# A change to a kernel

A Trainium2 kernel in raw Bass. Each change is traced through the code before it is run; then its result is given, and at the end why.

## The inputs

From the reference program:

~~~python
kernel_name = 'mk_decoder_postln_d1_seqx_r4_97d4a1'
~~~

The reference program's inputs, by name, type and shape:

~~~text
x: float32 [32, 128, 1024]
ctx_4096: float32 [32, 128, 1024]
L0_attn_wq: float32 [1024, 1024]
L0_attn_wk: float32 [256, 1024]
L0_attn_wv: float32 [256, 1024]
L0_attn_wo: float32 [1024, 1024]
L0_xattn_weight: float32 [128, 128, 3]
L0_ffn_A: float32 [8, 16, 1024]
L0_ffn_B: float32 [8, 1024, 16]
L0_ffn_Wr: float32 [8, 1024]
L0_ffn_br: float32 [8]
~~~

## The kernel

This version passes the check below. Parts that the changes do not touch are left out, as marked.

~~~python
from contextlib import ExitStack
import numpy as np
import concourse.bass as bass
from concourse import mybir
F32 = mybir.dt.float32
F32R = mybir.dt.float32r
ALU = mybir.AluOpType
ACT = mybir.ActivationFunctionType
AX = mybir.AxisListType
B, S, D = 32, 128, 1024
P = 128
KT = D // P
HEADS, KVH, DH = 32, 8, 32
NU = 2
NI = KVH // NU
NJ = HEADS // KVH
NC = NU * NJ
HALF = DH // 2
BANK = 512
KV = KVH * DH
NG = 3
SLOTS = NG * KT
R, H = 16, 8
HR = H * R
LOWW = HR + H
FFN_SCALE = float(H) * 2.0
LN_EPS = 1e-5
COS_EPS = 1e-8
MASKED = 1e30
TAPS = 3
CB = D // P
SIM_PAD = 16
SIM_TABLE = (0, 0, 1, 2, 2)
SB = 32
QB = S // SB
RUNS = [(-(-S * m // TAPS), S * (m + 1) // TAPS) for m in range(TAPS)]
EDGES = [RUNS[m][1] for m in range(TAPS - 1)]
assert [SIM_TABLE[2 * e + k] for e in range(2) for k in range(TAPS)] == \
    [(TAPS * c + k) // S for c in EDGES for k in range(TAPS)]
def after(t, per, k):
    return t * per + k
def arrivals(t, par):
    return (t - par) * (16 // 2) + 16
def wait(eng, sem, count):
    if isinstance(count, int) and count <= 0:
        return
    eng.wait_ge(sem, count)
def valid(t):
    return not isinstance(t, int) or 0 <= t < B
def at_step(t, n):
    return isinstance(t, int) and t == n
def steps(eng, step, first, last, lead, tail):
    lo, hi = first + lead, last - tail + 1
    assert lo % 2 == 0 and hi % 2 == 0
    for t in range(first, lo):
        step(t, t % 2)
    with eng.Fori(lo // 2, hi // 2) as i:
        step(i * 2, 0)
        step(i * 2 + 1, 1)
    for t in range(hi, last + 1):
        step(t, t % 2)
def later_weights(weights):
    lo = weights[:, NG * KT * BANK:2 * NG * KT * BANK]
    both = weights[:].rearrange("p (l m) -> p l m", l=2)
    rest = KT * D + D
    return (both[:, :, 0:KT * D].rearrange("p l (t n) -> p l t n", t=KT),
            both[:, :, KT * D:rest],
            lo[:, rest:rest + 2 * TAPS * P].rearrange("p (l n) -> p l n", l=2))
def build(nc, xT, x, ctx_in, wqkv, wo, wx, wa, wb, br, rope, mask, ident, out):
    ot_dram = nc.dram_tensor("ot_scratch", [B, P, D], F32, kind="Internal").ap()
    cs_dram = nc.dram_tensor("cs_scratch", [B, 2, D], F32, kind="Internal").ap()
    sim_dram = nc.dram_tensor("sim_scratch", [B, len(SIM_TABLE), D + SIM_PAD], F32, kind="Internal").ap()
    with ExitStack() as both:
        weights = both.enter_context(nc.sbuf_tensor("weights", [P, 2 * NG * KT * BANK], F32R))
        raw = both.enter_context(nc.sbuf_tensor("raw", [P, 2, D], F32))
        halves = both.enter_context(nc.sbuf_tensor("halves", [P, 2, 2, KT, S], F32R))
        wo_ps = [both.enter_context(nc.psum_tensor(f"wo_ps{n}", [P, BANK], F32)) for n in range(2)]
        xn0 = both.enter_context(nc.sbuf_tensor("xn0", [P, D], F32))
        kept = both.enter_context(nc.sbuf_tensor("kept", [P, D // 4 + BANK], F32))
        handoff = (
            xn0, [both.enter_context(nc.semaphore(f"xn_in{n}")) for n in range(2)],
            [both.enter_context(nc.semaphore(f"o_in{n}")) for n in range(2)],
            both.enter_context(nc.semaphore("o_hi")),
            both.enter_context(nc.semaphore("o_lo")),
            both.enter_context(nc.semaphore("wo_done")),
            [both.enter_context(nc.semaphore(f"ot_out{n}")) for n in range(NU)],
            both.enter_context(nc.semaphore("ot_read")),
            both.enter_context(nc.semaphore("sim_made")),
            both.enter_context(nc.semaphore("sim_out")),
            both.enter_context(nc.semaphore("added0")),
            both.enter_context(nc.semaphore("counted0")),
            both.enter_context(nc.sbuf_tensor("y0", [P, D], F32)),
            both.enter_context(nc.sbuf_tensor("stats0", [P, 2, 6], F32)),
            both.enter_context(nc.sbuf_tensor("xn1", [P, D], F32)),
            (kept[:, 0:D // 4], kept[:, D // 4:]))
        with ExitStack() as ctx:
            part1(nc, ctx, weights, raw, halves, wo_ps, handoff, xT, ctx_in, wqkv, wo, wx, wb,
                  rope, mask, ident, x, ot_dram, cs_dram, sim_dram)
        with ExitStack() as ctx:
            part2(nc, ctx, weights, raw, halves, wo_ps, handoff, x, wa, br, ident, ot_dram, sim_dram, out)
def part1(nc, ctx, weights, raw, halves, wo_ps, handoff, xT, ctx_in, wqkv, wo, wx, wb,
          rope, mask, ident, x, ot_dram, cs_dram, sim_dram):
    def sb(name, shape, dt=F32):
        return ctx.enter_context(nc.sbuf_tensor(name, shape, dt))
    def ps(name):
        return ctx.enter_context(nc.psum_tensor(name, [P, BANK], F32))
    def sem(name):
        return ctx.enter_context(nc.semaphore(name))
    w_sb = weights[:].rearrange("p (l g t n) -> p l g t n", l=2, g=NG, t=KT)
    xraw = raw[:].rearrange("p a (t s) -> p a t s", t=KT)
    xs = halves
    (xn0, xn_in, o_in, o_hi, o_lo, wo_done, ot_out, ot_read, sim_made, sim_out,
     added0, counted0, y0, stats0, xn1, kept) = handoff
    rope_t = sb("rope_t", [P, 2, 2, 1, DH])
    mask_t = sb("mask_t", [P, S])
    id_t = sb("id_t", [P, P])
    zero = sb("zero", [P, 1])
    rot1 = sb("rot1", [P, 2, BANK])
    rot2 = y0[:].rearrange("p (r n) -> p r n", r=2)
    qn = (xn0[:, BANK:D], xn0[:, 0:BANK])
    kx = [rot1[:, r, KV:BANK] for r in range(2)]
    v_new = sb("v_new", [P, 2, KV])
    v_t = sb("v_t", [P, 2, KV])
    qt = sb("qt", [P, NU, BANK])
    kt = sb("kt", [P, 2, KV])
    sm = sb("sm", [P, 2, BANK])
    smin = sb("smin", [P, 2, NI])
    pexp = sb("pexp", [P, 2, BANK])
    psum_row = sb("psum_row", [P, 2, NI])
    prec = sb("prec", [P, 2, NI])
    pn = sb("pn", [P, 2, BANK])
    blocks = sb("blocks", [P, NU, QB, NJ, NI, SB])
    pt = sb("pt", [P, NU, QB, NJ, NI, SB])
    ot = sb("ot", [P, NU, BANK])
    ctx_t = sb("ctx_t", [P, (CB + 1) * S])
    sq = xn1
    nb = sb("nb", [P, D])
    csum = sb("csum", [P, 2, CB])
    qkv_ps = wo_ps
    s_ps = [ps(f"s_ps{i}") for i in range(NI)]
    turn_ps = ps("turn_ps")
    pv_ps = ps("pv_ps")
    consts_in = sem("consts_in")
    w_in = [sem(f"w_in{n}") for n in range(8)]
    w_hi = sem("w_hi")
    w_lo = sem("w_lo")
    set_up = sem("set_up")
    x_in = [sem("x_in0"), sem("x_in1")]
    c_in = sem("c_in")
    x_hi = sem("x_hi")
    x_lo = sem("x_lo")
    qkv_done = sem("qkv_done")
    rope_read = sem("rope_read")
    roped = sem("roped")
    k_turned = sem("k_turned")
    kt_in = sem("kt_in")
    q_turned = sem("q_turned")
    qt_in = sem("qt_in")
    scored = sem("scored")
    masked = sem("masked")
    expd = sem("expd")
    inverted = sem("inverted")
    scaled = sem("scaled")
    v_in = sem("v_in")
    turned = sem("turned")
    p_in = [sem(f"p_in{u}") for u in range(NU)]
    pv_done = sem("pv_done")
    sq_done = sem("sq_done")
    nb_done = sem("nb_done")
    summed = sem("summed")
    cs_out = sem("cs_out")
    held = sem("held")
    later_in = [sem(f"later_in{n}") for n in range(3)]
    later_hi = sem("later_hi")
    later_lo = [sem("later_lo_dve"), sem("later_lo_pool")]
    cs_in = sem("cs_in")
    cs_edge = sem("cs_edge")
    root = sem("root")
    cos_step = sem("cos_step")
    LAST = B + 1
    LEAD, TAIL = 4, 4
    PERIOD = SLOTS // NC
    AHEAD = 4
    BEHIND = 2
    MOVES = 16 * QB * (QB + 1) // 2
    STAGES = 8
    WARM = 3
    WK = 2
    GP = KT // WK
    PIECES = NG * GP
    HD = D // 2
    block = ctx.enter_context(nc.Block())
    def stage(n):
        u, i = divmod(n % 4, NI // WK)
        home = (blocks, pt)[n % STAGES // 4]
        return home[:, u, i * 2:(i + 1) * 2].rearrange("p k j i q -> p k (j i q)")
    def w_piece(n, part):
        return w_sb[:, part, n // GP, (n % GP) * WK:(n % GP + 1) * WK, :]
    wo_sb, wb_sb, wx_sb = later_weights(weights)
    LATER = KT + 2
    BY_POOL = (1, 3, 5, 8, 9)
    landing = [raw[:, 1], ctx_t[:, 0:D], raw[:, 0]]
    def lands(n):
        return n % 3 if n < KT + 1 else 1
    def later_parts(n):
        src = landing[lands(n)]
        if n < KT:
            return [(src, wo_sb[:, 0, n], wo_sb[:, 1, n])]
        if n == KT + 1:
            return [(src, wb_sb[:, 0], wb_sb[:, 1])]
        return [(src[:, 0:TAPS * P], wx_sb[:, 0], wx_sb[:, 1])]
    def later_done(eng, n):
        by = n in BY_POOL
        wait(eng, later_lo[by], sum((m in BY_POOL) == by for m in range(n + 1)))
    QD = D // 4
    sqs, nbs, norm = nb[:, 0:QD + 1], nb[:, QD + 1:2 * QD + 1], nb[:, 2 * QD + 1:3 * QD + 2]
    own = rot1[:, 0, 0:QD]
    own_out = sem("own_out")
    right, ot_last = kept
    @block.sync
    def _(sp):
        def load_x(t, par):
            wait(sp, x_lo, after(t - 2, 2, 2))
            sp.dma_start(xraw[:, par], xT[t]).then_inc(x_in[par], 16)
        def load_ctx(t):
            wait(sp, sq_done, after(t - 1, 1, 1))
            wait(sp, nb_done, after(t - 1, 2, 2))
            first = ctx_in[t, 0, 0:1]
            sp.dma_start(ctx_t[:], bass.AP(tensor=first.tensor, offset=first.offset,
                                           ap=[[CB * S, P], [1, (CB + 1) * S]])).then_inc(c_in, 16)
        def move_v(t, par):
            wait(sp, pv_done, after(t - 2, NU, NU))
            wait(sp, rope_read, after(t, NG, 1))
            sp.dma_start(v_t[:, par], v_new[:, par]).then_inc(v_in, 16)
        def move_p(a, u):
            if at_step(a, 0):
                sp.wait_ge(set_up, 3)
            wait(sp, turned, after(a, NC, NJ * (u + 1)))
            if u == 1:
                wait(sp, pv_done, after(a - 1, NU, NU))
            for qb in range(QB):
                if at_step(a, B - 1) and u == 1 and qb == QB - 1:
                    continue
                for kb in range(qb + 1):
                    sp.dma_start(pt[kb * SB:(kb + 1) * SB, u, qb], blocks[qb * SB:(qb + 1) * SB, u, kb]
                                 ).then_inc(p_in[u], 16)
        def store_first_half(b):
            wait(sp, ot_read, after(b, NU, 1))
            sp.dma_start(ot_dram[b, :, 0:BANK], ot[:, 0]).then_inc(ot_out[0], 16)
        def store_later_half(b):
            wait(sp, ot_read, after(b, NU, 2))
            sp.dma_start(ot_dram[b, :, BANK:D], ot[:, 1]).then_inc(ot_out[1], 16)
        def load_later(n):
# ... lines 254 to 258 left out
            elif n == 2:
                wait(sp, o_lo, 2)
            else:
                later_done(sp, max(m for m in range(n) if lands(m) == lands(n)))
            dst, arrived = landing[lands(n)], later_in[lands(n)]
            if n < KT:
                sp.dma_start(dst, wo[:, n, :]).then_inc(arrived, 16)
            elif n == KT + 1:
                sp.dma_start(dst, wb).then_inc(arrived, 16)
            else:
                sp.dma_start(dst[:, 0:TAPS * P], wx).then_inc(arrived, 16)
        def load_o(t):
            wait(sp, x_lo, 2 * (B - 1 + t))
            if t == 1:
                later_done(sp, KT - 2)
            for u in range(NU):
                wait(sp, ot_out[u], after(t, 16, 16))
            sp.dma_start(raw[:, t], ot_dram[t]).then_inc(o_in[t], 16)
        def load_third_o():
            later_done(sp, KT)
            for u in range(NU):
                wait(sp, ot_out[u], after(2, 16, 16))
            sp.dma_start(raw[:, 0], ot_dram[2]).then_inc(o_in[0], 16)
        def load_sums():
            sums = cs_dram[0, 0, 0:1]
            sp.wait_ge(cs_out, 16 * B)
            sp.wait_ge(summed, B)
            for dst, at, width in ((sqs, 0, QD + 1), (nbs, D, QD)):
                sp.dma_start(dst, bass.AP(tensor=sums.tensor, offset=sums.offset + at,
                                          ap=[[2 * D, B], [QD, 4], [1, width]])).then_inc(cs_in, 16)
        def store_zeros():
            sp.wait_ge(set_up, 1)
            for row in range(2):
                sp.dma_start(sim_dram[:, row, 0:1], zero[0:B, :],
                             allow_slow_non_contiguous=True).then_inc(sim_out, 16)
        def store_sims():
            sp.wait_ge(sim_made, 1)
            sp.dma_start(sim_row(sim_dram, 2, 0), own).then_inc(own_out, 16)
            sp.wait_ge(sim_made, 2)
            for n, shift in ((0, 1), (1, 1), (3, 0), (4, 0)):
                sp.dma_start(sim_row(sim_dram, n, shift), right).then_inc(sim_out, 16)
        sp.dma_start(xraw[:, 0], xT[0]).then_inc(x_in[0], 16)
        for n in range(PIECES):
            wait(sp, w_lo, n - STAGES + 1)
            sp.dma_start(stage(n), wqkv[n // GP, :, (n % GP) * WK:(n % GP + 1) * WK, :]).then_inc(w_in[n % STAGES], 16)
            if n == GP + 1:
                sp.dma_start(rope_t[:], rope).then_inc(consts_in, 16)
                sp.dma_start(mask_t[:], mask).then_inc(consts_in, 16)
                sp.dma_start(id_t[:], ident).then_inc(consts_in, 16)
        load_x(1, 1)
        load_ctx(0)
        load_x(2, 0)
        store_zeros()
        def step(t, par):
            a, b, c = t - 1, t - 2, t - 3
            if valid(t + 1):
                if not at_step(t, 0) and not at_step(t, 1) and not at_step(t, 2):
                    load_x(t + 1, 1 - par)
                load_ctx(t + 1)
            if at_step(t, B - 2):
                load_o(0)
            if at_step(t, B - 1):
                load_later(1)
            if at_step(t, B):
                load_sums()
                load_later(5)
                load_later(6)
            if valid(a):
                move_v(a, 1 - par)
            if valid(b):
                move_p(b, 1)
            if valid(c) and not at_step(t, LAST):
                store_later_half(c)
            if at_step(t, LAST):
                store_first_half(b)
                store_sims()
            if at_step(t, B):
                load_later(7)
                load_later(8)
                load_o(1)
                wait(sp, q_turned, NU * B)
                sp.dma_start(xn0[:], x[0]).then_inc(xn_in[0], 16)
                sp.wait_ge(sq_done, B)
                sp.dma_start(xn1[:], x[1]).then_inc(xn_in[1], 16)
            if valid(a):
                wait(sp, pv_done, after(a - 1, NU, 1))
            if at_step(t, 1):
                load_x(3, 1)
            if valid(t):
                wait(sp, sq_done, after(t, 1, 1))
                wait(sp, summed, after(t, 1, 1))
                sums = cs_dram[t, 0, 0:1]
                sp.dma_start(bass.AP(tensor=sums.tensor, offset=sums.offset, ap=[[CB, P], [D, 2], [1, CB]]),
                             csum[:]).then_inc(cs_out, 16)
            if at_step(t, B - 1):
                load_later(2)
                load_later(3)
            if valid(a):
                move_p(a, 0)
            if at_step(t, B):
                load_later(9)
                load_third_o()
            if at_step(t, B - 2):
                load_later(0)
            if valid(b) and not at_step(t, LAST):
                store_first_half(b)
            if at_step(t, B):
                store_later_half(b)
            if at_step(t, B - 1):
                load_later(4)
        steps(sp, step, 0, LAST, LEAD, TAIL)
        sp.wait_ge(ot_out[0], 16 * B)
        sp.wait_ge(ot_out[1], 16 * (B - 1))
        sp.wait_ge(own_out, 16)
    @block.tensor
    def _(pe):
        def project(t, par, g, k):
            if g == 0 and k == 0:
                wait(pe, x_lo, after(t, 2, 2))
            if k == 0:
                wait(pe, rope_read, after(t, NG, g - 1))
            if isinstance(t, int) and t == 0 and k % WK == 0:
                pe.wait_ge(w_lo, g * GP + k // WK + 1)
            for n, (xl, wl) in enumerate(((0, 0), (0, 1), (1, 0))):
                mm = pe.matmul(qkv_ps[(par + g) % 2][:], xs[:, par, xl, k], w_sb[:, wl, g, k],
                               start=(k == 0 and n == 0), stop=(k == KT - 1 and n == 2))
            if k == KT - 1:
                mm.then_inc(qkv_done, 1)
        def turn_k(t, par):
            wait(pe, roped, after(t, NG, 1))
            wait(pe, qt_in, after(t - 1, NU, NU))
            for u in range(NU):
                mm = pe.transpose(turn_ps[:, u * P:(u + 1) * P], kx[par][:, u * P:(u + 1) * P], id_t[:])
            mm.then_inc(k_turned, 1)
        def turn_q(t, u):
            wait(pe, roped, after(t, NG, 2 + u))
            if u == 1:
                wait(pe, qt_in, after(t, NU, 1))
            else:
                wait(pe, kt_in, after(t, 1, 1))
            for j in range(NJ):
                mm = pe.transpose(turn_ps[:, j * P:(j + 1) * P], qn[u][:, j * P:(j + 1) * P], id_t[:])
            mm.then_inc(q_turned, 1)
        def score(a, par, u):
            wait(pe, qt_in, after(a, NU, u + 1))
            wait(pe, kt_in, after(a, 1, 1))
            wait(pe, masked, after(a, NC, NJ * u))
            for j in range(NJ):
                for i in range(NI):
                    rows = slice(i * DH, (i + 1) * DH)
                    mm = pe.matmul(s_ps[i][:, j * P:(j + 1) * P], qt[rows, u, j * P:(j + 1) * P],
                                   kt[rows, par, u * P:(u + 1) * P], start=True, stop=True,
                                   tile_position=(i * DH, 0))
            mm.then_inc(scored, 1)
        def weigh(a, par, u):
            wait(pe, p_in[u], after(a, MOVES, MOVES))
            if u == 0:
                wait(pe, v_in, after(a, 16, 16))
            wait(pe, ot_read, after(a, NU, u))
            for i in range(NI):
                g = NI * u + i
                mm = pe.matmul(pv_ps[32 * i:32 * i + 32, :].rearrange("d (j b q) -> d j b q", j=NJ, b=QB),
                               v_t[:, par, g * DH:(g + 1) * DH],
                               pt[:, u, :, :, i].rearrange("p b j q -> p j b q"), start=True, stop=True,
                               tile_position=(0, 32 * i))
            mm.then_inc(pv_done, 1)
        def project_out(t, n, k):
            if n == 0 and k == 0:
                wait(pe, o_lo, 2 * (t + 1))
            if t == 0 and n == 0:
                later_done(pe, k)
            if t == 0 and k == 0:
                wait(pe, rope_read, after(B - 1, NG, n + 2))
            if t == 1 and k == 0:
                wait(pe, added0, n + 1)
            for m, (ol, wl) in enumerate(((0, 0), (0, 1), (1, 0))):
                mm = pe.matmul(wo_ps[n][:], halves[:, t, ol, k], wo_sb[:, wl, k, n * BANK:(n + 1) * BANK],
                               start=(k == 0 and m == 0), stop=(k == KT - 1 and m == 2))
            if k == KT - 1:
                mm.then_inc(wo_done, 1)
        def step(t, par):
            a, b, c = t - 1, t - 2, t - 3
            if at_step(t, 0):
                pe.wait_ge(set_up, 2)
                for _ in range(WARM):
                    pe.matmul(s_ps[0][:], sm[:, 0, 0:P], sm[:, 0], start=True, stop=True)
                for s in range(SLOTS):
                    if s == 2 * KT:
                        pe.wait_ge(consts_in, 48)
                        turn_k(0, 0)
                    project(0, 0, s // KT, s % KT)
                turn_q(0, 0)
                for k in range(AHEAD):
                    project(1, 1, 0, k)
                return
            for s in range(SLOTS):
                if valid(a):
                    if s % (NJ * PERIOD) == 1:
                        score(a, 1 - par, s // (NJ * PERIOD))
                    if s == 9:
                        turn_q(a, 1)
                if s == 1 and valid(c) and not at_step(t, LAST):
                    weigh(c, 1 - par, 1)
                if s == 1 + NJ * PERIOD and valid(b):
                    weigh(b, par, 0)
                if s == 17 and at_step(t, LAST):
                    for k in range(KT):
                        project_out(1, 0, k)
                if s == 17 and (at_step(t, B) or at_step(t, LAST)):
                    weigh(b, par, 1)
                if valid(t):
                    if s == 17:
                        turn_k(t, par)
                    if s == 22:
                        turn_q(t, 0)
                    if not (at_step(t, 1) and s < AHEAD):
                        project(t, par, s // KT, s % KT)
                if at_step(t, B) and s % PERIOD > 0:
                    project_out(0, s % PERIOD - 1, s // PERIOD)
        steps(pe, step, 0, LAST, LEAD, TAIL)
    @block.vector
    def _(dve):
        def rotate(t, par, g):
            r = (par + g) % 2
            src, width = qkv_ps[r], KV if g == 0 else BANK
            tab = rope_t[:, 1 if g == 0 else 0]
            heads = width // DH
            wait(dve, qkv_done, after(t, NG, g + 1))
            wait(dve, roped, after(t, NG, g - 1))
            q3 = src[:, 0:width].rearrange("p (h d) -> p h d", d=DH)
            o1 = rot1[:, r, 0:width].rearrange("p (h d) -> p h d", d=DH)
            o2 = rot2[:, r, 0:width].rearrange("p (h d) -> p h d", d=DH)
            cos = tab[:, 0, 0].unsqueeze(1).broadcast_to([P, heads, DH])
            dve.tensor_tensor(o1, q3, cos, ALU.mult)
            sin = tab[:, 1, 0].rearrange("p (z d) -> p z d", z=2).unsqueeze(1).broadcast_to([P, heads, 2, HALF])
            first = src[:, HALF:HALF + 1]
            swapped = bass.AP(tensor=first.tensor, offset=first.offset,
                              ap=[list(first.ap[0]), [DH, heads], [-HALF, 2], [1, HALF]])
            ins = dve.tensor_tensor(o2.rearrange("p h (z d) -> p h z d", z=2), swapped, sin, ALU.mult)
            if g == 0:
                wait(dve, v_in, after(t - 1, 16, 0))
                ins = dve.tensor_copy(v_new[:, par], src[:, KV:2 * KV])
            ins.then_inc(rope_read, 1)
        def mask_min(a, c):
            u, j = divmod(c, NJ)
            wait(dve, scored, after(a, NU, u + 1))
            wait(dve, expd, after(a, NC, c - 1))
            dve.sem_inc(held)
            for i in range(NI):
                ins = dve.tensor_tensor_reduce(sm[:, c % 2, i * P:(i + 1) * P], s_ps[i][:, j * P:(j + 1) * P],
                                               mask_t[:], 1.0, 3e38, ALU.add, ALU.min, smin[:, c % 2, i:i + 1])
            ins.then_inc(masked, 1)
        def invert(a, c):
            wait(dve, expd, after(a, NC, c + 1))
            wait(dve, scaled, after(a, NC, c - 1))
            dve.reciprocal(prec[:, c % 2], psum_row[:, c % 2]).then_inc(inverted, 1)
        def turn_p(a, c):
            u, j = divmod(c, NJ)
            wait(dve, scaled, after(a, NC, c + 1))
            if j == 0:
                wait(dve, p_in[u], after(a, MOVES, 0))
            dve.transpose(blocks[:, u, :, j], pn[:, c % 2].rearrange("p (i b k) -> p b i k", i=NI, b=QB)
                          ).then_inc(turned, 1)
        def low_later(n):
            dve.wait_ge(later_hi, n + 1)
            for src, hi, lo in later_parts(n):
                ins = dve.tensor_tensor(lo, src, hi.bitcast(F32), ALU.subtract)
            ins.then_inc(later_lo[0], 1)
        def sum_neighbours(t):
            wait(dve, nb_done, after(t, 2, 2))
            wait(dve, cs_out, after(t, 16, 0))
            dve.tensor_reduce(csum[:, 1], nb[:].rearrange("p (j s) -> p j s", s=S), AX.X, ALU.add).then_inc(summed, 1)
        def neighbours_of_second():
            dve.wait_ge(c_in, 16 * 2)
            dve.wait_ge(summed, 1)
            dve.tensor_tensor(nb[:], ctx_t[:, 0:D], ctx_t[:, S:S + D], ALU.mult).then_inc(nb_done, 2)
        def add_first(half):
            cols = slice(half * BANK, (half + 1) * BANK)
            dve.wait_ge(wo_done, half + 1)
            dve.wait_ge(xn_in[0], 16)
            dve.wait_ge(roped, NG * B)
            dve.tensor_tensor(y0[:, cols], wo_ps[half][:], xn0[:, cols], ALU.add).then_inc(added0, 1)
            dve.wait_ge(added0, half + 1)
            dve.bn_stats(stats0[:, half], y0[:, cols]).then_inc(counted0, 1)
        def invert_norms():
            dve.wait_ge(root, 1)
            dve.tensor_scalar(norm, norm, COS_EPS, None, ALU.max).then_inc(cos_step, 1)
            dve.wait_ge(cos_step, 1)
            dve.reciprocal(norm, norm).then_inc(cos_step, 1)
        def cosine(m):
            value, total = ((own, sqs[:, 0:QD]), (right, nbs))[m]
            dve.wait_ge(cos_step, 2 + m)
            dve.tensor_tensor(value, norm[:, 0:QD], norm[:, m:QD + m], ALU.mult).then_inc(cos_step, 1)
            dve.wait_ge(cos_step, 3 + m)
            dve.tensor_tensor(value, value, total, ALU.mult).then_inc(sim_made, 1)
        for n in range(PIECES):
            dve.wait_ge(w_hi, n + 1)
            dve.tensor_tensor(w_piece(n, 1), stage(n), w_piece(n, 0).bitcast(F32), ALU.subtract).then_inc(w_lo, 1)
            if n == 2 * GP - 1:
                dve.wait_ge(consts_in, 48)
                rotate(0, 0, 0)
            if n == PIECES - 2:
                rotate(0, 0, 1)
        def step(t, par):
            a, b = t - 1, t - 2
            if at_step(t, 0):
                dve.wait_ge(x_hi, 2)
                dve.tensor_tensor(xs[:, 1, 1], xraw[:, 1], xs[:, 1, 0].bitcast(F32), ALU.subtract).then_inc(x_lo, 2)
                return
            for p in range(NC):
                if p == 0 and valid(a):
                    rotate(a, 1 - par, 2)
                if p == 0 and valid(b):
                    invert(b, NC - 1)
                if p == 5 and valid(t):
                    rotate(t, par, 1)
                if at_step(t, 1) and p == 4:
                    neighbours_of_second()
                if valid(a):
                    mask_min(a, p)
                if p > 0 and valid(a):
                    invert(a, p - 1)
                if at_step(t, 1) and p == 1:
                    sum_neighbours(0)
                if p == 3 and valid(t) and not at_step(t, 1) or at_step(t, 1) and p == 6:
                    sum_neighbours(t)
                if p < BEHIND and valid(b):
                    turn_p(b, NC - BEHIND + p)
                if p >= BEHIND and valid(a):
                    turn_p(a, p - BEHIND)
                if p == 2 and valid(t):
# ... lines 590 to 607 left out
    def _(act):
        def high_x(t, par):
            wait(act, x_in[par], arrivals(t, par))
            wait(act, qkv_done, after(t - 2, NG, NG))
            nc.scalar.copy(xs[:, par, 0], xraw[:, par]).then_inc(x_hi, 1)
        def square(t):
            wait(act, c_in, after(t, 16, 16))
            wait(act, cs_out, after(t, 16, 0))
            for j in range(CB):
                cols = slice(j * S, (j + 1) * S)
                ins = nc.scalar.activation(sq[:, cols], ctx_t[:, cols], ACT.Square, accum_out=csum[:, 0, j:j + 1])
            ins.then_inc(sq_done, 1)
        def copy_q(t, u):
            wait(act, q_turned, after(t, NU, u + 1))
            wait(act, scored, after(t - 1, NU, u + 1))
            nc.scalar.copy(qt[:, u], turn_ps[:]).then_inc(qt_in, 1)
        def copy_k(t, par):
            wait(act, k_turned, after(t, 1, 1))
            wait(act, scored, after(t - 2, NU, NU))
            nc.scalar.copy(kt[:, par], turn_ps[:, 0:KV]).then_inc(kt_in, 1)
        def exponent(a, c):
            wait(act, masked, after(a, NC, c + 1))
            wait(act, scaled, after(a, NC, c - 1))
            wait(act, inverted, after(a, NC, c - 1))
            for i in range(NI):
                ins = nc.scalar.activation(pexp[:, c % 2, i * P:(i + 1) * P], sm[:, c % 2, i * P:(i + 1) * P],
                                           ACT.Exp, bias=smin[:, c % 2, i:i + 1], scale=-1.0,
                                           accum_out=psum_row[:, c % 2, i:i + 1])
            ins.then_inc(expd, 1)
        def read_ot(a, u):
            wait(act, pv_done, after(a, NU, u + 1))
            if not (at_step(a, B - 1) and u == 1):
                wait(act, ot_out[u], after(a, 16, 0))
            nc.scalar.copy(ot_last if at_step(a, B - 1) and u == 1 else ot[:, u], pv_ps[:]).then_inc(ot_read, 1)
        def move_last_row():
            qb = QB - 1
            act.wait_ge(turned, NC * B)
            act.wait_ge(pv_done, NU * (B - 1))
            for kb in range(QB):
                act.dma_start(pt[kb * SB:(kb + 1) * SB, 1, qb], blocks[qb * SB:(qb + 1) * SB, 1, kb]
                              ).then_inc(p_in[1], 16)
        def high_later(n):
            act.wait_ge(qkv_done, after(B - 1, NG, min(n // (KT // 2), 2) + 1))
            parts = later_parts(n)
            arrived = [m for m in range(n + 1) if lands(m) == lands(n)]
            act.wait_ge(later_in[lands(n)], 16 * sum(len(later_parts(m)) for m in arrived))
            for src, hi, _ in parts:
                ins = nc.scalar.copy(hi, src)
            ins.then_inc(later_hi, 1)
# ... lines 657 to 660 left out
        def load_fourth_o():
            act.wait_ge(o_lo, 4)
            for u in range(NU):
                act.wait_ge(ot_out[u], 16 * 4)
            act.dma_start(raw[:, 1], ot_dram[3]).then_inc(o_in[1], 16)
        def take_root():
            act.wait_ge(cs_in, 16 * 2)
            act.wait_ge(cs_edge, 1)
            nc.scalar.activation(norm, sqs, ACT.Sqrt).then_inc(root, 1)
        def high_out(t):
            act.wait_ge(o_in[t], 16)
            act.wait_ge(qkv_done, after(B - 2 + t, NG, NG))
            nc.scalar.copy(halves[:, t, 0].rearrange("p t s -> p (t s)"), raw[:, t]).then_inc(o_hi, 1)
        def step(t, par):
            a, b, c = t - 1, t - 2, t - 3
            if at_step(t, 0):
# ... lines 677 to 680 left out
                return
            if valid(t) and not at_step(t, 1):
                square(t)
            for p in range(NC):
# ... lines 685 to 688 left out
                if p == 2 and valid(t + 1):
                    high_x(t + 1, 1 - par)
                if p == 3 and valid(c) and not at_step(t, LAST):
                    read_ot(c, 1)
                if p == 5 and valid(b) and not at_step(t, LAST):
                    read_ot(b, 0)
                if p == 7 and at_step(t, LAST):
# ... lines 696 to 726 left out
    def _(pool):
        def low_x(t, par, half):
            k = slice(half * KT // 2, (half + 1) * KT // 2)
            wait(pool, x_hi, after(t, 1, 1))
            pool.tensor_tensor(xs[:, par, 1, k], xraw[:, par, k], xs[:, par, 0, k].bitcast(F32),
                               ALU.subtract).then_inc(x_lo, 1)
        def neighbour(t, half):
            lo, hi = half * HD, (half + 1) * HD
            wait(pool, c_in, after(t, 16, 16))
            wait(pool, summed, after(t - 1, 1, 1))
            pool.tensor_tensor(nb[:, lo:hi], ctx_t[:, lo:hi], ctx_t[:, lo + S:hi + S], ALU.mult).then_inc(nb_done, 1)
        def add_k(t, par):
            r = par % 2
            wait(pool, rope_read, after(t, NG, 1))
            wait(pool, k_turned, after(t - 1, 1, 1))
            pool.tensor_tensor(kx[par], rot1[:, r, 0:KV], rot2[:, r, 0:KV], ALU.add).then_inc(roped, 1)
        def add_q(t, par, u):
            r = (par + 1 + u) % 2
            wait(pool, rope_read, after(t, NG, 2 + u))
            wait(pool, q_turned, after(t - 1, NU, u + 1))
            pool.tensor_tensor(qn[u][:], rot1[:, r], rot2[:, r], ALU.add).then_inc(roped, 1)
        def scale(a, c):
            wait(pool, inverted, after(a, NC, c + 1))
            wait(pool, turned, after(a, NC, c - 1))
            pool.tensor_tensor(pn[:, c % 2].rearrange("p (i s) -> p i s", i=NI),
                               pexp[:, c % 2].rearrange("p (i s) -> p i s", i=NI),
                               prec[:, c % 2].unsqueeze(2).broadcast_to([P, NI, S]), ALU.mult).then_inc(scaled, 1)
# ... lines 754 to 759 left out
        def low_later(n):
            pool.wait_ge(later_hi, n + 1)
            for src, hi, lo in later_parts(n):
                ins = pool.tensor_tensor(lo, src, hi.bitcast(F32), ALU.subtract)
            ins.then_inc(later_lo[1], 1)
        def low_out(t, half):
            cols = slice(half * HD, (half + 1) * HD)
            pool.wait_ge(o_hi, t + 1)
            hi, lo = (halves[:, t, part].rearrange("p t s -> p (t s)")[:, cols] for part in range(2))
            pool.tensor_tensor(lo, raw[:, t, cols], hi.bitcast(F32), ALU.subtract).then_inc(o_lo, 1)
        def step(t, par):
            a, b = t - 1, t - 2
# ... lines 772 to 777 left out
            for p in range(NC):
# ... lines 779 to 790 left out
                if at_step(t, 1) and p in (6, 7):
                    neighbour(2, p - 6)
                if p in (5, 7) and valid(t + 1) and not at_step(t, 1):
                    neighbour(t + 1, (p - 5) // 2)
                if at_step(t, B - 1):
# ... lines 796 to 807 left out
def sim_row(sim_dram, n, shift):
    row = sim_dram[0, n, 0:1]
    return bass.AP(tensor=row.tensor, offset=row.offset + shift,
                   ap=[[len(SIM_TABLE) * (D + SIM_PAD), B], [D // 4, 4], [1, D // 4]])
def part2(nc, ctx, weights, raw, halves, wo_ps, handoff, x, wa, br, ident, ot_dram, sim_dram, out):
    def sb(name, shape, dt=F32):
        return ctx.enter_context(nc.sbuf_tensor(name, shape, dt))
    def ps(name):
        return ctx.enter_context(nc.psum_tensor(name, [P, BANK], F32))
    def sem(name):
        return ctx.enter_context(nc.semaphore(name))
    wo_sb, wb_sb, wx_sb = later_weights(weights)
    wx_sb = wx_sb.rearrange("p l (k o) -> p l k o", k=TAPS)
    PB = 3
# ... lines 822 to 879 left out
    LAST = B + 2
    LEAD, TAIL = 6, 5
    UNITS = 2 * TAPS
    SLOTS2 = 2 * KT
    CONV_AT = (9, 11, 13, 15, 17, 20)
    FIRST_CONV_AT = (15, 16, 17, 18, 19, 20)
    LOWCHAIN = 2
    def ffn_place(t):
        return wo_ps if at_step(t, B - 2) else ffn_ps
    def conv_at(t):
        return FIRST_CONV_AT if at_step(t, 0) else CONV_AT
    block = ctx.enter_context(nc.Block())
    @block.sync
    def _(sp):
        def load_o(t, par):
            wait(sp, o_lo, after(t - 2, 2, 2))
            sp.dma_start(oraw[:, par], ot_dram[t]).then_inc(o_in[par], 16)
        def load_xn(t, par):
            wait(sp, added[0], after(t - 2, 2, 2))
            sp.dma_start(xn[par][:], x[t]).then_inc(xn_in[par], 16)
        def load_att(t, h):
            cols = slice(h * BANK, (h + 1) * BANK)
            wait(sp, prod_done, after(t - 1, UNITS, TAPS * (h + 1)))
            for (first, last), row in zip(RUNS, (0, 2, 3)):
                sp.dma_start(att[first:last, :, cols],
                             sim_dram[t, row, cols].unsqueeze(0).unsqueeze(0).broadcast_to([last - first, TAPS, BANK])
                             ).then_inc(att_in[h], 16)
            rows = sim_dram[t, 0:TAPS, cols]
            both_edges = bass.AP(tensor=rows.tensor, offset=rows.offset, ap=[[2 * (D + SIM_PAD), 2]] + [list(d) for d in rows.ap])
            sp.dma_start(att[EDGES[0]:EDGES[1] + 1:EDGES[1] - EDGES[0], :, cols], both_edges).then_inc(att_in[h], 16)
        sp.wait_ge(sim_out, 16 * 6)
        load_att(0, 0)
        load_att(0, 1)
        def step(t, par):
# ... lines 914 to 916 left out
            if at_step(t, 4):
                for u in range(NU):
                    sp.wait_ge(ot_out[u], 16 * B)
            if valid(t + 2) and not at_step(t, 0) and not at_step(t, 1):
                load_o(t + 2, par)
            if valid(t + 1) and not at_step(t, 0):
                load_xn(t + 1, 1 - par)
            if valid(t) and not at_step(t, 0):
                load_att(t, 0)
            if at_step(t, 1):
# ... lines 927 to 929 left out
            if valid(t - 3):
                wait(sp, normed[2], after(t - 3, 1, 1))
                sp.dma_start(out[t - 3], res[:, 1 - par]).then_inc(stored[1 - par], 16)
            if valid(t) and not at_step(t, 0):
                load_att(t, 1)
        steps(sp, step, 0, LAST, LEAD, TAIL)
        for par in range(2):
            sp.wait_ge(stored[par], 16 * B // 2)
    @block.tensor
    def _(pe):
        def project(t, par, n, k):
            if n == 0 and k == 0:
                wait(pe, o_lo, after(t, 2, 2))
            if k == 0:
                wait(pe, added[0], after(t - 1, 2, n + 1))
            for m, (ol, wl) in enumerate(((0, 0), (0, 1), (1, 0))):
                mm = pe.matmul(wo_ps[n][:], os_t[:, par, ol, k], wo_sb[:, wl, k, n * BANK:(n + 1) * BANK],
                               start=(k == 0 and m == 0), stop=(k == KT - 1 and m == 2))
            if k == KT - 1:
                mm.then_inc(wo_done, 1)
        def convolve(t, m):
            h, k = divmod(m, TAPS)
            wait(pe, prod_lo, after(t, UNITS, m + 1))
            if k == 0:
                wait(pe, added[1], after(t - 1, 2, h + 1))
            for n, (wl, xl) in enumerate(((0, 0), (1, 0), (0, 1))):
                mm = pe.matmul(conv_ps[h][:], wx_sb[:, wl, k], prods[:, m % PB, xl],
                               start=(k == 0 and n == 0), stop=(k == TAPS - 1 and n == 2))
            mm.then_inc(conv_done, 1)
        def turn_x2(t, par, n):
            if at_step(t, 0) and n == 0:
                pe.wait_ge(consts_in, 48)
            wait(pe, normed[1], after(t, 1, 1))
            if at_step(t, B - 2):
                pe.wait_ge(added[0], 2 * (B - 1) + n + 1)
            else:
                last = t - 2 if at_step(t, B - 1) else t - 1
                wait(pe, added[2], after(last, 2, n + 1))
            for k in range(NJ):
                c = (n * NJ + k) * P
                mm = pe.transpose(ffn_place(t)[n][:, k * P:(k + 1) * P], x2[:, par, c:c + P], id_t[:])
            mm.then_inc(x2_turned, 1)
        def reduce_rank(t):
            wait(pe, xt_in, after(t, 2, 2))
            for k in range(KT):
                mm = pe.matmul(ffn_place(t)[0][:, 0:LOWW], xt[:, k], wa_t[:, k * LOWW:(k + 1) * LOWW],
                               start=(k == 0), stop=(k == KT - 1))
            mm.then_inc(low_done, 1)
        def turn_low(t):
            wait(pe, gated_done, after(t, 1, 1))
            pe.transpose(ffn_place(t)[1][:, 0:S], gated[:], id_t[:]).then_inc(low_turned, 1)
        def expand(t):
            wait(pe, lt_lo, after(t, 1, 1))
            for n in range(2):
                for m, (ll, wl) in enumerate(((0, 0), (0, 1), (1, 0))):
                    mm = pe.matmul(ffn_place(t)[n][:], lt[:, ll], wb_sb[:, wl, n * BANK:(n + 1) * BANK],
                                   start=(m == 0), stop=(m == 2))
                mm.then_inc(ffn_done, 1)
        def step(t, par):
            o, c, f, z = t, t - 1, t - 2, t - 3
            for s in range(SLOTS2):
# ... lines 991 to 999 left out
                if valid(f):
                    if s in (11, 12):
                        turn_x2(f, par, s - 11)
                    if s == 14:
                        reduce_rank(f)
                if valid(o) and not at_step(o, 0) and not (at_step(o, 1) and s < KT):
                    project(o, par, s // KT, s % KT)
        steps(pe, step, 0, B - 1, LEAD, TAIL - 3)
# ... lines 1008 to 1025 left out
    def _(dve):
# ... lines 1027 to 1029 left out
        def add(t, par, n, half):
            cols = slice(half * BANK, (half + 1) * BANK)
            if n == 0:
                wait(dve, wo_done, after(t, 2, half + 1))
                if half == 0:
                    wait(dve, xn_in[par], arrivals(t, par))
                dst = yz[0][:, cols]
                ins = dve.tensor_tensor(dst, wo_ps[half][:], xn[par][:, cols], ALU.add)
            elif n == 1:
                wait(dve, conv_done, after(t, UNITS, TAPS * (half + 1)))
                wait(dve, normed[1], after(t - 1, 1, 1))
                dst = yz[1][:, cols]
                ins = dve.tensor_tensor(dst, conv_ps[half][:], x1[:, par, 1 + half * BANK:1 + (half + 1) * BANK], ALU.add)
            else:
                wait(dve, ffn_done, after(t, 2, half + 1))
                wait(dve, normed[2], after(t - 1, 1, 1))
                dst = y3[:, cols]
                ins = dve.scalar_tensor_tensor(dst, ffn_place(t)[half][:], FFN_SCALE, x2[:, par, cols], ALU.mult, ALU.add)
            ins.then_inc(added[n], 1)
        def count(t, n, half):
            src = y3 if n == 2 else yz[n]
            dve.wait_ge(added[n], after(t, 2, half + 1))
            dve.bn_stats(stats[n][:, half], src[:, half * BANK:(half + 1) * BANK]).then_inc(counted[n], 1)
        def average(t, n):
            dve.wait_ge(counted[n], after(t, 2, 2))
            dve.sem_inc(held)
            dve.bn_aggr(mv[n][:], stats[n][:]).then_inc(averaged[n], 1)
            dve.wait_ge(averaged[n], after(t, 1, 1))
            dve.tensor_scalar(nmean[n][:], mv[n][:, 0:1], -1.0, None, ALU.mult)
            dve.tensor_scalar(var[n][:], mv[n][:, 1:2], LN_EPS, None, ALU.add).then_inc(var_done[n], 1)
        def multiply(t, par, m):
            h, k = divmod(m, TAPS)
            if k == 0:
                wait(dve, att_in[h], after(t, 64, 64))
            wait(dve, prod_lo, after(t, UNITS, m - PB + 1))
            if m == 0:
                dve.wait_ge(normed[0], after(t, 1, 1))
            dve.tensor_tensor(prod[:, m % PB], att[:, k, h * BANK:(h + 1) * BANK],
                              x1[:, par, h * BANK + k:h * BANK + k + BANK], ALU.mult).then_inc(prod_done, 1)
        def route(t):
            if at_step(t, 0):
                dve.wait_ge(consts_in, 48)
            wait(dve, low_done, after(t, 1, 1))
            dve.tensor_tensor(logit[:], ffn_place(t)[0][:, HR:LOWW], br_t[:], ALU.add).then_inc(low_step, 1)
            dve.wait_ge(low_step, after(t, LOWCHAIN, 1))
            dve.tensor_reduce(nmax[:], logit[:], AX.X, ALU.max, negate=True).then_inc(gate_in, 1)
        def gate_low(t):
            wait(dve, gate_done, after(t, 1, 1))
            dve.reciprocal(grec[:], gsum[:]).then_inc(low_step, 1)
            dve.wait_ge(low_step, after(t, LOWCHAIN, 2))
            dve.scalar_tensor_tensor(gated[:].rearrange("p (h r) -> p h r", h=H),
                                     ffn_place(t)[0][:, 0:HR].rearrange("p (h r) -> p h r", h=H), grec[:],
                                     gate[:].unsqueeze(2).broadcast_to([P, H, R]),
                                     ALU.mult, ALU.mult).then_inc(gated_done, 1)
        def low_lt(t):
            wait(dve, lt_hi, after(t, 1, 1))
            dve.tensor_tensor(lt[:, 1], ffn_place(t)[1][:, 0:S], lt[:, 0].bitcast(F32), ALU.subtract).then_inc(lt_lo, 1)
        def step(t, par):
            c, f, z = t - 1, t - 2, t - 3
            if valid(c):
                if not at_step(c, 0):
                    add(c, 1 - par, 0, 1)
                    count(c, 0, 1)
# ... lines 1093 to 1109 left out
            if valid(c):
                multiply(c, 1 - par, 2)
            if valid(t) and not at_step(t, 0):
                add(t, par, 0, 0)
                count(t, 0, 0)
# ... lines 1115 to 1126 left out
        def finish(t):
            for half in range(2):
                add(t, t % 2, 2, half)
                count(t, 2, half)
            average(t, 2)
# ... lines 1132 to 1157 left out
    def _(act):
        def high_o(t, par):
            wait(act, o_in[par], arrivals(t, par))
            wait(act, wo_done, after(t - 2, 2, 2))
            nc.scalar.copy(os_t[:, par, 0].rearrange("p t s -> p (t s)"), oraw[:, par]).then_inc(o_hi, 1)
        def high_prod(t, m):
            wait(act, prod_done, after(t, UNITS, m + 1))
            wait(act, conv_done, after(t, UNITS, m - PB + 1))
            nc.scalar.copy(prods[:, m % PB, 0], prod[:, m % PB]).then_inc(prod_hi, 1)
        def normalise1(t, par):
            wait(act, shifted[0], after(t, 1, 1))
            nc.scalar.activation(x1[:, par, 1:D + 1], yz[0][:], ACT.Identity, bias=shift[0][:],
                                 scale=rstd[0][:]).then_inc(normed[0], 1)
        def normalise2(t, par):
            wait(act, shifted[1], after(t, 1, 1))
            nc.scalar.activation(x2[:, par], yz[1][:], ACT.Identity, bias=shift[1][:],
                                 scale=rstd[1][:]).then_inc(normed[1], 1)
        def copy_x2(t, n):
            wait(act, x2_turned, after(t, 2, n + 1))
            wait(act, low_done, after(t - 1, 1, 1))
            nc.scalar.copy(xt[:, n * NJ:(n + 1) * NJ].rearrange("p t s -> p (t s)"),
                           ffn_place(t)[n][:]).then_inc(xt_in, 1)
        def gates(t):
            wait(act, gate_in, after(t, 1, 1))
            wait(act, gated_done, after(t - 1, 1, 1))
            nc.scalar.activation(gate[:], logit[:], ACT.Exp, bias=nmax[:], accum_out=gsum[:]).then_inc(gate_done, 1)
        def high_lt(t):
            wait(act, low_turned, after(t, 1, 1))
            wait(act, ffn_done, after(t - 1, 2, 2))
            nc.scalar.copy(lt[:, 0], ffn_place(t)[1][:, 0:S]).then_inc(lt_hi, 1)
        def normalise3(t, par):
            wait(act, shifted[2], after(t, 1, 1))
            wait(act, stored[par], arrivals(t, par) - 16)
            nc.scalar.activation(res[:, par], y3[:], ACT.Identity, bias=shift[2][:], scale=rstd[2][:]).then_inc(normed[2], 1)
        def step(t, par):
            c, f, z = t - 1, t - 2, t - 3
            early = not at_step(t, 0) and not at_step(t, 1)
            if valid(t + 1) and early:
                high_o(t + 1, 1 - par)
# ... lines 1197 to 1241 left out
    def _(pool):
        def low_o(t, par, half):
            cols = slice(half * D // 2, (half + 1) * D // 2)
            wait(pool, o_hi, after(t, 1, 1))
            hi, lo = (os_t[:, par, part].rearrange("p t s -> p (t s)")[:, cols] for part in range(2))
            pool.tensor_tensor(lo, oraw[:, par, cols], hi.bitcast(F32), ALU.subtract).then_inc(o_lo, 1)
        def invert_root(t, n):
            wait(pool, var_done[n], after(t, 1, 1))
            wait(pool, normed[n], after(t - 1, 1, 1))
            pool.tensor_tensor(rstd[n][:], var[n][:], power[:], ALU.pow).then_inc(rstd_done[n], 1)
            pool.wait_ge(rstd_done[n], after(t, 1, 1))
            pool.tensor_tensor(shift[n][:], nmean[n][:], rstd[n][:], ALU.mult).then_inc(shifted[n], 1)
        def low_prod(t, m):
            wait(pool, prod_hi, after(t, UNITS, m + 1))
            pool.tensor_tensor(prods[:, m % PB, 1], prod[:, m % PB], prods[:, m % PB, 0].bitcast(F32),
                               ALU.subtract).then_inc(prod_lo, 1)
        pool.wait_ge(set_up, 3)
        def step(t, par):
            c, f, z = t - 1, t - 2, t - 3
            early = not at_step(t, 0) and not at_step(t, 1)
            if valid(c):
                invert_root(c, 0)
# ... lines 1264 to 1293 left out
def rope_tables():
    inv = np.float32(1.0) / np.float32(10000.0) ** (np.arange(0, DH, 2, dtype=np.float32) / np.float32(DH))
    angle = np.arange(S, dtype=np.float32)[:, None] * inv[None, :].astype(np.float32)
    cos = np.concatenate([np.cos(angle)] * 2, axis=1)
    sin = np.concatenate([-np.sin(angle), np.sin(angle)], axis=1)
    scale = np.array([-float(DH) ** -0.5, 1.0])
    tab = scale[None, :, None, None] * np.stack([cos, sin], axis=1)[:, None]
    return np.ascontiguousarray(tab.astype(np.float32).reshape(S, 2, 2, 1, DH))
def kernel(**inputs):
# ... lines 1303 to 1306 left out
    q = f["L0_attn_wq"].reshape(*heads, D).transpose(0, 2, 1, 3, 4).reshape(D, D)
    cols = np.concatenate([f["L0_attn_wk"], f["L0_attn_wv"], q]).reshape(NG, BANK, KT, P)
    low = np.concatenate([f["L0_ffn_A"].reshape(HR, D), f["L0_ffn_Wr"]]).reshape(LOWW, KT, P)
    keys = np.arange(S)
    arrays = {
        "xT": f["x"].reshape(B, S, KT, P).transpose(0, 3, 2, 1),
        "x": f["x"],
        "ctx": np.concatenate([f["ctx_4096"].transpose(0, 2, 1), np.zeros((B, 1, S), np.float32)], axis=1),
        "wqkv": cols.transpose(0, 3, 2, 1),
        "wo": f["L0_attn_wo"].reshape(D, *heads).transpose(2, 4, 1, 3, 0).reshape(P, KT, D),
        "wx": f["L0_xattn_weight"].transpose(1, 2, 0).reshape(S, TAPS * S),
# ... lines 1318 to 1326 left out
    args = [nc.dram_tensor(k, v.shape, mybir.dt.from_np(v.dtype), kind="ExternalInput").ap()
            for k, v in arrays.items()]
    out = nc.dram_tensor("out", (B, S, D), F32, kind="ExternalOutput").ap()
# ... lines 1330 to 1333 left out
~~~

## The check

Each version is built for the chip and then run in the instruction-level simulator with its race detector on. The run must end, and the outputs must be finite and agree with the reference within bounds. A version can fail by a data race, a semaphore race, a deadlock, NaN or inf, wrong values, a read of memory that it has not written, or a refusal by the build. The simulator fills memory that was never written with NaN and refuses most reads of bytes that still belong to an earlier tile. The race detector takes semaphore waits and drains, with what follows from them, as order. Queue order serves between TensorE's matmuls and transposes, except in the row-tile case below; on another engine it does not order a compute instruction's write after an earlier compute instruction's read, whatever the distance. It also counts as data races, when nothing orders them, two engines on one PSUM bank and 32-partition quadrant, reads included; two matmuls from different row tiles of one tiling mode into one bank and quadrant; and two Pool instructions in which different Q7 cores both read or both write the same 16 partitions, the cores being counted from each operand's start partition. A wait on an engine's compute instruction covers its earlier compute instructions. Most reads of SBUF or PSUM bytes last written under another tensor's name are refused, padding included.

## Change 1, to the kernel above

~~~diff
--- before.py
+++ after.py
@@ -379,9 +379,18 @@
                 wait(pe, rope_read, after(t, NG, g - 1))
             if isinstance(t, int) and t == 0 and k % WK == 0:
                 pe.wait_ge(w_lo, g * GP + k // WK + 1)
-            for n, (xl, wl) in enumerate(((0, 0), (0, 1), (1, 0))):
-                mm = pe.matmul(qkv_ps[(par + g) % 2][:], xs[:, par, xl, k], w_sb[:, wl, g, k],
-                               start=(k == 0 and n == 0), stop=(k == KT - 1 and n == 2))
+            bank = qkv_ps[(par + g) % 2]
+            if g == 0 and not at_step(t, 0):
+                part, first = divmod(k * 2, KT)
+                cols = slice(part * KV, (part + 1) * KV)
+                for kk in (first, first + 1):
+                    for n, (xl, wl) in enumerate(((0, 0), (0, 1), (1, 0))):
+                        mm = pe.matmul(bank[:, cols], xs[:, par, xl, kk], w_sb[:, wl, 0, kk, cols],
+                                       start=(kk == 0 and n == 0), stop=(kk == KT - 1 and n == 2))
+            else:
+                for n, (xl, wl) in enumerate(((0, 0), (0, 1), (1, 0))):
+                    mm = pe.matmul(bank[:], xs[:, par, xl, k], w_sb[:, wl, g, k],
+                                   start=(k == 0 and n == 0), stop=(k == KT - 1 and n == 2))
             if k == KT - 1:
                 mm.then_inc(qkv_done, 1)
         def turn_k(t, par):
~~~

### Trace

1. The diff has one hunk, inside `project` of part1 on TensorE.
- `bank` names `qkv_ps[(par + g) % 2]`, that is `wo_ps0` or `wo_ps1`, each `[P, BANK]` fp32, one PSUM bank.
- For `g == 0` and every step but 0, call `k` issues six matmuls into `bank[:, cols]` (256 columns) from `xs[:, par, xl, kk]` and `w_sb[:, wl, 0, kk, cols]`, with `start` and `stop` keyed on `kk`.
- The other cases keep the old three full-width matmuls. The waits on `x_lo`, `rope_read`, `w_lo` and the increment of `qkv_done` at `k == KT - 1` are unchanged.

2. Which calls take the new branch? `at_step(t, 0)` is true only for the integer 0. Step 0's `project(0, 0, ...)` keeps the old path. `project(1, 1, 0, k)` for k = 0..3 at the end of step 0 takes the new one, as do k = 4..7 in step 1 (`not (at_step(t, 1) and s < AHEAD)`). Inside `Fori`, `t` is a register expression, `at_step` is false, and the new branch runs; `k`, `par` and `g` remain Python integers, so `divmod` is resolved at build time.

3. The loop by hand, KT = 8, KV = 256:
- k=0: divmod(0,8) = (0,0), cols 0:256, kk 0,1
- k=1: (0,2), kk 2,3
- k=2: (0,4), kk 4,5
- k=3: (0,6), kk 6,7
- k=4: divmod(8,8) = (1,0), cols 256:512, kk 0,1
- k=5: (1,2), kk 2,3
- k=6: (1,4), kk 4,5
- k=7: (1,6), kk 6,7

Each half gets 8 values of kk times 3 terms, 24 matmuls. `start` is true at (k=0, kk=0, n=0) and (k=4, kk=0, n=0); `stop` at (k=3, kk=7, n=2) and (k=7, kk=7, n=2). Per column the sum has the same terms in the same order as before.

4. Shapes. `xs[:, par, xl, kk]` is [128, 128] F32R, the stationary operand, as before. `w_sb` is `p l g t n` with n = 512, so `w_sb[:, wl, 0, kk, cols]` is [128, 256], unit step, in SBUF. The output is [128, 256] fp32 starting at byte 0 or byte 1024 of the bank, ending at byte 2048 at most. It stays within one bank, starts at partition 0, and is 4-byte aligned. Group 0 holds `wk` then `wv` (`np.concatenate([wk, wv, q]).reshape(NG, BANK, KT, P)`), so part 0 is K and part 1 is V, matching `src[:, 0:width]` and `src[:, KV:2 * KV]` in `rotate`. Operand dtypes and memories are legal for TensorE; the Trainium skill does not say that a float32r matmul needs a 512-wide moving operand.

5. Does the second `start` at k=4 spoil the K half? The Trainium skill, "PSUM — Partial Sum Buffer", states that a first matmul clears the written-bits of the whole 2 KiB bank on the quadrants it writes, leaves the data in place, and that the danger is a group still open whose next matmul then overwrites. At k=4 the K group has ended: its last matmul is (k=3, kk=7, n=2), and the same page says matmuls start and complete in program order. No later matmul without `start` addresses columns 0:256 before the bank's next use. The K sums stay readable by VectorE with their bits clear.

6. Does anything else write this bank between k=0 and k=7? In `step`, slot 1 issues `score` into `s_ps` and `weigh` into `pv_ps`, other tensors in other banks. Between k=3 and k=4 of t=1 lie `score(0, 0, 0)` at s=1 and nothing on `qkv_ps`. `project_out` writes `wo_ps` only at t = B and LAST, where `valid(t)` is false. So the V group, opened at k=4, overwrites at kk=0, n=0 and accumulates through k=7 undisturbed.

7. Does the first `start` at k=0 leave the V columns wrong? It clears the bits of columns 256:512, which keep the old Q sums of the bank's previous group. At k=4 they are overwritten by a matmul with `start`. Nobody reads them in between, as the next step shows. The following user of the bank, `g = 2` of the same t (bank `(par + 2) % 2`), begins with a full-width `start`, so stale bits do not reach it.

8. The reader. `rotate(t, par, 0)` waits `qkv_done >= after(t, NG, 1)`. The increment is still attached to `mm` at `k == KT - 1`, now the matmul (kk=7, n=2) into 256:512, the last one issued for the group. Counts: t=1 gives 4, t=16 gives 49, t=31 gives 94, as before, one increment per group. A wait on that instruction covers the earlier TensorE instructions, including the K half finished at k=3. Both halves are complete when VectorE reads `q3`, `swapped` and the V columns.

9. Write after read on the bank. At k=0, `wait(pe, rope_read, after(t, NG, g - 1))` with g=0 needs 3t - 1. For t=1 that is 2, the increment of `rotate(0, 0, 1)`, which read bank (0+1)%2 = 1, the bank of (par=1, g=0). For t=2 it is 5, `rotate(1, 1, 1)` on bank 0; for t=31 it is 92, `rotate(30, 0, 1)` on bank 1. The wait stands on the PE queue ahead of all 48 matmuls, so both column halves are written after that read, and no VectorE access to the bank overlaps them.

10. Reads moved earlier: call k=0 now reads `xs[..., 1]` and k=3 reads kk=7. `wait(pe, x_lo, after(t, 2, 2))` at g=0, k=0 needs both halves of `low_x` (k 0:4 and 4:8), which follow `x_hi`; for t=1 the single VectorE subtraction adds 2 over the whole of `xs[:, 1, 1]`. All eight kk are therefore written by k=0. For the weights, the earliest new call is `project(1, 1, 0, 0)`, after step 0 waited `w_lo >= g * GP + k // WK + 1` up to 2*4 + 3 + 1 = 12 = PIECES. Group 0 is fully loaded, under the same tensor `weights`.

11. Reads moved later: kk=0 of `xs` and of group 0's weights is read again at k=4. Overwriters are `high_x`, waiting `qkv_done >= after(t - 2, NG, NG)`, and `high_later`, waiting `after(B - 1, NG, min(n // 4, 2) + 1)`, at least 94. `low_x` and `low_later` follow through `x_hi` and `later_hi`. Every such count is reached only after the k=7 matmul of group 0, which is the last reader. The call sites in `step` are partly left out; the printed waits decide this.

12. Size and progress. No wait or increment is added or removed, so no cycle forms and no semaphore count changes. No SBUF or PSUM is added. The PE stream grows by 24 matmuls per step.

13. Weighing. No race, stale read or wrong sum follows from the printed lines. The riskiest new access is the second `start` into `bank[:, 256:512]` at k=4, which clears the bits of the K half; it is closed by `stop=(kk == KT - 1 and n == 2)` falling at k=3 with no later accumulation into 0:256, and by `qkv_done` staying on the k=7 matmul. The remaining risk is a builder rule on narrower float32r matmuls or on two groups in one bank before a read. The version is expected to pass.

Verdict before the run: it passes the check (chance of passing: 90 in 100).

### Result

The version passed the check. It also gave the right result on a Trainium2 chip.

## Why change 1 passed

A near version failed with a data race:

~~~text
PsumBankConflict: PSUM bank conflict (core 0): DVE READ(wo_ps1) and the earlier PE WRITE(wo_ps1) both use PSUM bank 1, partitions 0-31, and nothing orders them: the earlier instruction is PE instruction #145 and engine DVE is only synchronized with PE instructions through #121.
Prior Instruction I-702 :  PE Matmult out=[dt.float32@wo_ps1_set+256:[[512, 128], [1, 256]]] in=[dt.float32r@weights_set+3840:[[24576, 128], [1, 256]], dt.float32r@halves_set+3968:[[4096, 128], [1, 128]]] start_tensor_calc=False stop_tensor_calc=True tile_size=(128, 128) tile_position=(0, 0)  update:S[qkv_done]++1
[cut]
~~~

From that version to this one:

~~~diff
--- before.py
+++ after.py
@@ -151,5 +151,4 @@
     x_lo = sem("x_lo")
     qkv_done = sem("qkv_done")
-    k_done = sem("k_done")
     rope_read = sem("rope_read")
     roped = sem("roped")
@@ -389,12 +388,8 @@
                         mm = pe.matmul(bank[:, cols], xs[:, par, xl, kk], w_sb[:, wl, 0, kk, cols],
                                        start=(kk == 0 and n == 0), stop=(kk == KT - 1 and n == 2))
-                if k == KT // 2 - 1:
-                    mm.then_inc(k_done, 1)
             else:
                 for n, (xl, wl) in enumerate(((0, 0), (0, 1), (1, 0))):
                     mm = pe.matmul(bank[:], xs[:, par, xl, k], w_sb[:, wl, g, k],
                                    start=(k == 0 and n == 0), stop=(k == KT - 1 and n == 2))
-                if g == 0 and k == KT - 2:
-                    mm.then_inc(k_done, 1)
             if k == KT - 1:
                 mm.then_inc(qkv_done, 1)
@@ -498,8 +493,5 @@
             tab = rope_t[:, 1 if g == 0 else 0]
             heads = width // DH
-            if g == 0 and not at_step(t, 0):
-                wait(dve, k_done, after(t, 1, 1))
-            else:
-                wait(dve, qkv_done, after(t, NG, g + 1))
+            wait(dve, qkv_done, after(t, NG, g + 1))
             wait(dve, roped, after(t, NG, g - 1))
             q3 = src[:, 0:width].rearrange("p (h d) -> p h d", d=DH)
@@ -514,5 +506,4 @@
             ins = dve.tensor_tensor(o2.rearrange("p h (z d) -> p h z d", z=2), swapped, sin, ALU.mult)
             if g == 0:
-                wait(dve, qkv_done, after(t, NG, 1))
                 wait(dve, v_in, after(t - 1, 16, 0))
                 ins = dve.tensor_copy(v_new[:, par], src[:, KV:2 * KV])
~~~

The change splits group 0 into two accumulation groups in one PSUM bank: K in columns 0:256 (k = 0 to 3), V in 256:512 (k = 4 to 7). The sums survive because the K group ends before the second `start`; the Trainium skill, "PSUM — Partial Sum Buffer", says such a matmul clears bits, not data.

The weak place is the finished K half, which shares its bank with 24 V matmuls still to come. `rotate` keeps `wait(dve, qkv_done, after(t, NG, g + 1))`, and `mm.then_inc(qkv_done, 1)` stays on the last matmul of `k == KT - 1`, so VectorE enters the bank only after both halves.

The near version replaced that wait by `wait(dve, k_done, after(t, 1, 1))`, raised at `k == KT // 2 - 1`. The message shows VectorE synchronized through PE #121 while I-702, PE #145, writes `wo_ps1_set+256` and updates `qkv_done`: 145 − 121 = 24, the V matmuls. Counting the printed matmuls and transposes from step 0, #105 ends the K half of t = 1, #121 the 16 matmuls of `score(0, 0, 0)` and #145 the V half, so this is t = 1; `k_done` alone covers only #105, and #121 was likely reached through `scored`. The reader is cut from the message; it is likely the first `tensor_tensor` on `q3`.

The deciding rule, two unordered engines on one bank and quadrant conflict, is in the message and on that skill page; that disjoint columns do not help is on the skill page alone, as the reader's columns are cut from the message. The near version on a chip: not run.

The trace in hindsight. Only step 11 is partly false, and its conclusion stands. Step 8 decided it: `qkv_done` stays on the k = 7 matmul (4, 49, 94 for t = 1, 16, 31), and the near version fails where that wait is loosened. Step 9 added that no VectorE access overlaps the 48 matmuls, without stating the bank rule for disjoint columns. Step 5 closed the written-bits question. The build and the chip run settle both doubts of step 13: 256-wide float32r matmuls and two successive groups in one bank are accepted and gave the right result. Step 11 noted that call sites of `step` are partly left out and relied on the printed waits. Its list of overwriters misses `high_out`, which also writes `halves`, after `qkv_done` 93 and 96, and group 0 is the last reader of its weights only: groups 1 and 2 read `xs` later, which the waits of `high_x` and `high_out` on the third group cover.

To carry over. When one matmul group is split into column halves of a single PSUM bank, check that the first group ends before the second `start`, and, where TensorE does not wait for the read between the halves, that another engine's read of either half waits on the last matmul of both halves, not on the last matmul of the first half alone.
